# A change to a kernel

A Trainium2 kernel in Tile for eight cores. Each change is traced through the code before it is run; then its result is given, and at the end why.

## The kernel

This version passes the check below.

~~~python
import ml_dtypes
import numpy as np
import concourse.bass as bass
from concourse import mybir
from concourse.replica_groups import get_cc_xor_peer_info
BF = mybir.dt.bfloat16
F32 = mybir.dt.float32
AF = mybir.ActivationFunctionType
OP = mybir.AluOpType
B2 = ("core_a", "core_b")
T = 1601
NT = 13
TP = 1616
def input_shard_spec():
    return {
        "x": (B2, None, None),
        "ctx_4096": (B2, None, None),
        "mask_BxSxS2_ff0": (B2, None, None),
        "L0_xattn_wq": (None, "hbm"),
        "L0_xattn_wk": (None, "hbm"),
        "L0_xattn_wv": (None, "hbm"),
        "L0_xattn_wo": ("hbm", None),
        "L0_ffn_gate": (("core_a", "core_b", "hbm"), None),
    }
def _rope_table():
    inv = 1.0 / 10000.0 ** (np.arange(0, 128, 2, dtype=np.float64) / 128)
    ang = inv[:, None] * np.arange(T)[None, :]
    tab = np.zeros((128, 2, TP), np.float32)
    tab[:64, 0, :T] = np.cos(ang)
    tab[64:, 0, :T] = np.cos(ang)
    tab[:64, 1, :T] = -np.sin(ang)
    tab[64:, 1, :T] = np.sin(ang)
    return tab.astype(ml_dtypes.bfloat16)
def kernel(tc, ins, outs):
    nc = tc.nc
    out = outs[0]
    x = ins["x"][0]
    ctx = ins["ctx_4096"][0]
    mask = ins["mask_BxSxS2_ff0"][0]
    wq, wk, wv, wo = (ins["L0_xattn_w" + n] for n in "qkvo")
    gate = ins["L0_ffn_gate"]
    fk, fb = ins["L0_ffn_kernel"], ins["L0_ffn_bias"]
    la, lb = ins["L0_ffn_lora_A"], ins["L0_ffn_lora_B"]
    las, lbs = ins["L0_ffn_lora_A_shared"], ins["L0_ffn_lora_B_shared"]
    tab_d = nc.inline_tensor(_rope_table(), name="rope_tab")
    eye_d = nc.inline_tensor(np.eye(128).astype(ml_dtypes.bfloat16), name="eye")
    i32_d = nc.inline_tensor(np.tile(np.eye(32), (4, 1)).astype(np.float32), name="eye32")
    pid = nc.sync.partition_id()
    hb = nc.sync.snap(pid % 2)
    offs = [nc.sync.snap((1 - hb) * 128), nc.sync.snap(hb * 128)]
    with (
        tc.sbuf_pool(name="w", bufs=1) as W,
        tc.sbuf_pool(name="pp", bufs=4) as PP,
        tc.sbuf_pool(name="rp", bufs=3) as RP,
        tc.sbuf_pool(name="sm", bufs=2) as SM,
        tc.psum_pool(name="ps", bufs=2) as PS,
        tc.psum_pool(name="po", bufs=1) as PO,
    ):
        nc.scalar.preload_act_table_set("natural_log_exp_and_others")
        ctxT = W.tile([128, 4, TP], BF, name="ctxT")
        ctxl = W.tile([128, 4, 16], BF, name="ctxl")
        wk_s = W.tile([128, 4, 512], BF, name="wk_s")
        wv_s = W.tile([128, 4, 512], BF, name="wv_s")
        wq_s = W.tile([128, 4, 2048], BF, name="wq_s")
        wo_s = W.tile([128, 16, 512], BF, name="wo_s")
        x_s = W.tile([128, 2, 512], BF, name="x_s")
        tab = W.tile([128, 2, TP], BF, name="tab")
        tabq = W.tile([128, 2, 2, 128], BF, name="tabq")
        eye = W.tile([128, 128], BF, name="eye_s")
        mT = W.tile([128, 2, NT, 128], BF, name="mT")
        ml = W.tile([128, 2, 65], BF, name="ml")
        kT = W.tile([128, 4, TP], BF, name="kT")
        qT = W.tile([128, 2, 16, 128], BF, name="qT")
        V = W.tile([128, NT, 4, 129], BF, name="V")
        S = W.tile([128, 2, 16], F32, name="S")
        nc.scalar.dma_start(out=wk_s[:], in_=wk.rearrange("(c p) n -> p c n", p=128))
        nc.sync.dma_start_transpose(ctxT[:, :, 0:512], ctx[0:512, :])
        nc.scalar.dma_start(out=tab[:], in_=tab_d[:])
        nc.sync.dma_start_transpose(ctxT[:, :, 512:1024], ctx[512:1024, :])
        nc.sync.dma_start_transpose(ctxT[:, :, 1024:1600], ctx[1024:1600, :])
        nc.sync.dma_start_transpose(ctxl[:], ctx[1585:1601, :])
        nc.vector.tensor_copy(ctxT[:, :, 1600:1601], ctxl[:, :, 15:16])
        for h in range(2):
            nc.sync.dma_start(out=x_s[:, h, :], in_=x[bass.ds(offs[h], 128), :])
        nc.gpsimd.dma_start(out=eye[:], in_=eye_d[:])
        for g in range(4):
            nc.scalar.dma_start(
                out=wq_s[:, :, g * 512 : g * 512 + 512],
                in_=wq[:, g * 512 : g * 512 + 512].rearrange("(c p) n -> p c n", p=128),
            )
        nc.gpsimd.dma_start(out=wv_s[:], in_=wv.rearrange("(c p) n -> p c n", p=128))
        for h in range(2):
            nc.sync.dma_start(out=tabq[:, :, h, :], in_=tab_d[:, :, bass.ds(offs[h], 128)])
            nc.sync.dma_start_transpose(mT[:, h, 0:12, :], mask[bass.ds(offs[h], 128), 0:1536])
            nc.sync.dma_start(out=ml[:, h, :], in_=mask[bass.ds(offs[h], 128), 1536:1601])
        nc.gpsimd.dma_start(out=wo_s[:], in_=wo.rearrange("(c p) n -> p c n", p=128))
        nc.gpsimd.memset(V[:, :, :, 128:129], 1.0)
        eps = W.tile([128, 1], F32, name="eps")
        nc.vector.memset(eps[:], 1e-5)
        def layernorm(src, dst):
            st = SM.tile([128, 6], F32, name="bn_st")
            mv = SM.tile([128, 2], F32, name="bn_mv")
            rs = SM.tile([128, 1], F32, name="bn_rs")
            nc.vector.bn_stats(st[:], src)
            nc.vector.bn_aggr(mv[:], st[:])
            nc.scalar.activation(rs[:], mv[:, 1:2], AF.Ln, bias=eps[:])
            nc.scalar.activation(rs[:], rs[:], AF.Exp, scale=-0.5)
            nc.vector.tensor_scalar(dst, src, mv[:, 0:1], rs[:], OP.subtract, OP.mult)
        for h in range(4):
            for b0, n in ((0, 1024), (1024, T - 1024)):
                ps = PS.tile([128, 1024], F32, name="s")
                for s0 in range(0, n, 512):
                    m = min(512, n - s0)
                    for c in range(4):
                        nc.tensor.matmul(
                            ps[:, s0 : s0 + m],
                            wk_s[:, c, h * 128 : h * 128 + 128],
                            ctxT[:, c, b0 + s0 : b0 + s0 + m],
                            start=c == 0,
                            stop=c == 3,
                        )
                sl = slice(b0, b0 + n)
                raw = RP.tile([128, 1024], BF, name="raw")
                sw = RP.tile([128, 1024], BF, name="sw")
                nc.scalar.copy(raw[:, 0:n], ps[:, 0:n])
                nc.sync.dma_start(out=sw[0:64, 0:n], in_=raw[64:128, 0:n])
                nc.sync.dma_start(out=sw[64:128, 0:n], in_=raw[0:64, 0:n])
                nc.vector.tensor_tensor(kT[:, h, sl], raw[:, 0:n], tab[:, 0, sl], OP.mult)
                nc.vector.tensor_tensor(sw[:, 0:n], sw[:, 0:n], tab[:, 1, sl], OP.mult)
                nc.vector.tensor_tensor(kT[:, h, sl], kT[:, h, sl], sw[:, 0:n], OP.add)
        xn = W.tile([128, 2, 512], BF, name="xn")
        xT = W.tile([128, 4, 2, 128], BF, name="xT")
        for h in range(2):
            layernorm(x_s[:, h, :], xn[:, h, :])
        pt = PO.tile([128, 4, 2, 128], BF, name="m")
        for h in range(2):
            for c in range(4):
                nc.tensor.transpose(pt[:, c, h, :], xn[:, h, c * 128 : c * 128 + 128], eye[:])
        nc.vector.tensor_copy(xT[:], pt[:])
        for g in range(4):
            ps = PS.tile([128, 4, 2, 128], F32, name="s")
            for j in range(4):
                for c in range(4):
                    nc.tensor.matmul(
                        ps[:, j, :, :],
                        wq_s[:, c, (4 * g + j) * 128 : (4 * g + j) * 128 + 128],
                        xT[:, c, :, :],
                        start=c == 0,
                        stop=c == 3,
                    )
            sl = slice(4 * g, 4 * g + 4)
            raw = RP.tile([128, 2, 4, 128], BF, name="raw")
            sw = RP.tile([128, 2, 4, 128], BF, name="sw")
            nc.scalar.copy(raw[:], ps[:].rearrange("p j h n -> p h j n"))
            nc.sync.dma_start(out=sw[0:64], in_=raw[64:128])
            nc.sync.dma_start(out=sw[64:128], in_=raw[0:64])
            cs = tabq[:, 0].unsqueeze(2).broadcast_to([128, 2, 4, 128])
            sn = tabq[:, 1].unsqueeze(2).broadcast_to([128, 2, 4, 128])
            nc.vector.tensor_tensor(qT[:, :, sl, :], raw[:], cs, OP.mult)
            nc.vector.tensor_tensor(sw[:], sw[:], sn, OP.mult)
            nc.vector.tensor_tensor(qT[:, :, sl, :], qT[:, :, sl, :], sw[:], OP.add)
        pm = PO.tile([128, 2, 128], BF, name="m")
        for h in range(2):
            nc.tensor.transpose(pm[0:65, h, :], ml[:, h, :], eye[:])
        nc.scalar.activation(mT[0:65, :, 12, :], pm[0:65], AF.Exp)
        for h in range(2):
            nc.scalar.activation(mT[:, h, 0:12, :], mT[:, h, 0:12, :], AF.Exp)
        for t in range(0, NT, 2):
            ps = PS.tile([128, 2, 512], F32, name="s")
            tt = [u for u in (t, t + 1) if u < NT]
            n = 128 if t < 12 else 65
            for j, u in enumerate(tt):
                for c in range(4):
                    nc.tensor.matmul(
                        ps[0:n, j, :],
                        ctxT[:, c, u * 128 : u * 128 + n],
                        wv_s[:, c, :],
                        start=c == 0,
                        stop=c == 3,
                    )
            for j, u in enumerate(tt):
                src = ps[0:n, j, :].rearrange("p (g d) -> p g d", g=4)
                if j == 0:
                    nc.scalar.copy(V[0:n, u, :, 0:128], src)
                else:
                    nc.vector.tensor_copy(V[0:n, u, :, 0:128], src)
        weff = W.tile([128, 4, 512], BF, name="weff")
        fk_s = W.tile([128, 4, 512], BF, name="fk_s")
        bias_b = W.tile([128, 512], BF, name="bias_b")
        nc.gpsimd.dma_start(out=fk_s[:], in_=fk.rearrange("(c p) n -> p c n", p=128))
        nc.gpsimd.dma_start(out=bias_b[:], in_=fb[:].unsqueeze(0).broadcast_to([128, 512]))
        a_s = W.tile([128, 4, 512], BF, name="a_s")
        nc.gpsimd.dma_start(out=a_s[:], in_=la[:, :, :].flatten().rearrange("(c p i) -> p c i", p=128, i=512))
        ab = W.tile([64, 512], BF, name="ab")
        nc.gpsimd.dma_start(out=ab[32:64, :], in_=las[:, :])
        b_s = W.tile([128, 4, 16, 32], BF, name="b_s")
        for c in range(4):
            nc.gpsimd.dma_start(out=b_s[:, c], in_=lb[:, c * 128 : c * 128 + 128, :].rearrange("n o r -> o n r"))
        bcat = W.tile([128, 4, 64], BF, name="bcat")
        nc.gpsimd.dma_start(out=bcat[:, :, 32:64], in_=lbs[:, :].rearrange("(c o) r -> o c r", o=128))
        gb = W.tile([128, 16], BF, name="gb")
        nc.gpsimd.dma_start(out=gb[:], in_=gate[:, :].broadcast_to([128, 16]))
        i32 = W.tile([128, 32], F32, name="i32_s")
        nc.gpsimd.dma_start(out=i32[:], in_=i32_d[:])
        gcol = W.tile([128, 4], BF, name="gcol")
        for n4 in range(4):
            nc.gpsimd.dma_start(
                out=gcol[n4 * 32 : n4 * 32 + 32, :],
                in_=gate[0].rearrange("(c n) -> n c", n=4)[n4 : n4 + 1, :].broadcast_to([32, 4]),
            )
        sel = W.tile([128, 4, 32], BF, name="sel")
        for c in range(4):
            nc.vector.tensor_scalar(sel[:, c, :], i32[:], gcol[:, c : c + 1], None, OP.mult)
        pa = PO.tile([128, 512], F32, name="m")
        for c in range(4):
            nc.tensor.matmul(pa[0:32, :], sel[:, c, :], a_s[:, c, :], start=c == 0, stop=c == 3)
        nc.scalar.copy(ab[0:32, :], pa[0:32, :])
        bw = W.tile([128, 4, 16, 32], F32, name="bw")
        for c in range(4):
            nc.gpsimd.tensor_tensor(
                bw[:, c], b_s[:, c], gb[:].unsqueeze(2).broadcast_to([128, 16, 32]), OP.mult
            )
        beff = W.tile([128, 4, 32], F32, name="beff")
        for c in range(4):
            nc.vector.reduce_sum(beff[:, c, :], bw[:, c].rearrange("p n r -> p r n"), axis=mybir.AxisListType.X)
        nc.vector.tensor_copy(bcat[:, :, 0:32], beff[:])
        pb = PO.tile([128, 4, 128], BF, name="m")
        for c in range(4):
            nc.tensor.transpose(pb[0:64, c, :], bcat[:, c, :], eye[:])
        bT = W.tile([64, 512], BF, name="bT")
        nc.vector.tensor_copy(bT[:], pb[0:64].rearrange("p c n -> p (c n)"))
        for c in range(4):
            pw = PO.tile([128, 512], F32, name="m")
            nc.tensor.matmul(pw[:], ab[:, c * 128 : c * 128 + 128], bT[:], start=True, stop=True)
            nc.vector.tensor_tensor(weff[:, c, :], pw[:], fk_s[:, c, :], OP.add)
        recv = W.tile([128, 512], BF, name="recv")
        gath = W.tile([128, 8, 512], BF, name="gath")
        part = W.tile([128, 512], BF, name="part")
        y_s = W.tile([128, 512], BF, name="y_s")
        def attention(hf):
            acc = PO.tile([128, 512], F32, name="acc")
            for g in range(4):
                o = PO.tile([128, 2, 512], F32, name="o")
                ov = o[:, :, 0:258].rearrange("p b (j e) -> p b j e", e=129)
                for t in range(0, NT, 2):
                    tt = [u for u in (t, t + 1) if u < NT]
                    n, k = (128, 2) if t < 12 else (65, 1)
                    st = PS.tile([128, 2, 512], F32, name="s")
                    for j, u in enumerate(tt):
                        nc.tensor.matmul(
                            st[0:n, j, :],
                            kT[:, g, u * 128 : u * 128 + n],
                            qT[:, hf, 4 * g : 4 * g + 4, :],
                            start=True,
                            stop=True,
                        )
                    p = PP.tile([128, 2, 4, 128], BF, name="p")
                    nc.scalar.activation(
                        p[0:n, 0:k], st[0:n, 0:k, :].rearrange("p j (h q) -> p j h q", h=4), AF.Exp, scale=128.0**-0.5
                    )
                    nc.vector.tensor_tensor(
                        p[0:n, 0:k],
                        p[0:n, 0:k],
                        mT[0:n, hf, t : t + k, :].unsqueeze(2).broadcast_to([n, k, 4, 128]),
                        OP.mult,
                    )
                    for j, u in enumerate(tt):
                        for h in range(4):
                            nc.tensor.matmul(
                                ov[:, h // 2, h % 2, :],
                                p[0:n, j, h, :],
                                V[0:n, u, g, :],
                                start=u == 0 and h % 2 == 0,
                                stop=u == 12,
                                skip_group_check=True,
                            )
                r = SM.tile([128, 2, 2], F32, name="r")
                ss = S[:, hf, 4 * g : 4 * g + 4].rearrange("p (b j) -> p b j", b=2)
                nc.vector.tensor_copy(ss, ov[:, :, :, 128])
                nc.vector.reciprocal(r[:], ss)
                on = SM.tile([128, 2, 2, 128], BF, name="on")
                nc.vector.tensor_tensor(
                    on[:], ov[:, :, :, 0:128], r[:].unsqueeze(3).broadcast_to([128, 2, 2, 128]), OP.mult
                )
                po = PO.tile([128, 4, 128], BF, name="m")
                for h in range(4):
                    nc.tensor.transpose(po[:, h, :], on[:, h // 2, h % 2, :], eye[:])
                oT = SM.tile([128, 4, 128], BF, name="oT")
                nc.vector.tensor_copy(oT[:], po[:])
                for h in range(4):
                    nc.tensor.matmul(
                        acc[:], oT[:, h, :], wo_s[:, 4 * g + h, :], start=g == 0 and h == 0, stop=g == 3 and h == 3
                    )
            return acc
        groups = [list(range(8))]
        acc = attention(0)
        nc.scalar.copy(part[:], acc[:])
        with tc.collective(replica_groups=groups, shared_outs=[recv[:], gath[:]], sems=2) as cc:
            for arm in tc.SwitchCoreId([mybir.EngineType.Pool]):
                peer = get_cc_xor_peer_info(arm.logical, 1, node_id_4=arm.node_id_4)
                cc.remote_dma(
                    recv[:],
                    part[:],
                    remote_sem=cc.sems[0],
                    pid=peer.peer_pid,
                    routing_id=peer.peer_routing_id,
                    dma_engine_mask=peer.peer_dma_mask,
                )
                nd = bin(peer.peer_dma_mask).count("1")
                cc.wait_inc(cc.sems[0], nd, acquire=[recv[:]])
            acc = attention(1)
            xr = W.tile([128, 512], F32, name="xr")
            nc.vector.tensor_tensor(xr[:], x_s[:, 1, :], recv[:], OP.add)
            x1 = W.tile([128, 512], F32, name="x1")
            nc.vector.tensor_tensor(x1[:], acc[:], xr[:], OP.add)
            x1n = W.tile([128, 512], BF, name="x1n")
            layernorm(x1[:], x1n[:])
            nc.gpsimd.tensor_tensor(x1[:], x1[:], bias_b[:], OP.add)
            pf = PO.tile([128, 4, 128], BF, name="m")
            for c in range(4):
                nc.tensor.transpose(pf[:, c, :], x1n[:, c * 128 : c * 128 + 128], eye[:])
            x1T = W.tile([128, 4, 128], BF, name="x1T")
            nc.vector.tensor_copy(x1T[:], pf[:])
            py = PO.tile([128, 512], F32, name="acc")
            for c in range(4):
                nc.tensor.matmul(py[:], x1T[:, c, :], weff[:, c, :], start=c == 0, stop=c == 3)
            nc.vector.tensor_tensor(y_s[:], py[:], x1[:], OP.add)
            for arm in tc.SwitchCoreId([mybir.EngineType.Pool]):
                r = arm.logical % 8
                if r:
                    peer = get_cc_xor_peer_info(arm.logical, r, node_id_4=arm.node_id_4)
                    cc.remote_dma(
                        gath[:, r, :],
                        y_s[:],
                        remote_sem=cc.sems[1],
                        pid=peer.peer_pid,
                        routing_id=peer.peer_routing_id,
                        dma_engine_mask=peer.peer_dma_mask,
                    )
                else:
                    total = sum(
                        bin(get_cc_xor_peer_info(arm.logical + s, s, node_id_4=arm.node_id_4).peer_dma_mask).count("1")
                        for s in range(1, 8)
                    )
                    cc.wait_inc(cc.sems[1], total, acquire=[gath[:]])
            of = out[:, :, :].flatten().rearrange("(r p f) -> p r f", r=8, p=128)
            nc.sync.dma_start(out=of[:, 0, :], in_=y_s[:])
            pid0 = nc.sync.partition_id()
            with tc.If(pid0 == 0):
                nc.sync.dma_start(out=of[:, 1:8, :], in_=gath[:, 1:8, :])
~~~

## The check

Each version is built for the chip and then run in the instruction-level simulator with its race detector on. The run must end, and the outputs must be finite and agree with the reference within bounds. A version can fail by a data race, a semaphore race, a deadlock, NaN or inf, wrong values, a read of memory that it has not written, or a refusal by the build. The simulator fills memory that was never written with NaN and refuses most reads of bytes that still belong to an earlier tile. Tile gives a tile its slot at its first write; tiles of one tag take their slots in the order in which the code first writes them, while other ready work may be reordered; a deadlock over slots is found when the kernel is built.

## Change 1, to the kernel above

~~~diff
--- before.py
+++ after.py
@@ -54,7 +54,9 @@
         tc.sbuf_pool(name="rp", bufs=3) as RP,
         tc.sbuf_pool(name="sm", bufs=2) as SM,
         tc.psum_pool(name="ps", bufs=2) as PS,
-        tc.psum_pool(name="po", bufs=1) as PO,
+        tc.psum_pool(name="po", bufs=3) as POO,
+        tc.psum_pool(name="pm", bufs=1) as PO,
+        tc.manual_schedule(engines={mybir.EngineType.PE, mybir.EngineType.SP}),
     ):
         nc.scalar.preload_act_table_set("natural_log_exp_and_others")
         ctxT = W.tile([128, 4, TP], BF, name="ctxT")
@@ -74,26 +76,27 @@
         V = W.tile([128, NT, 4, 129], BF, name="V")
         S = W.tile([128, 2, 16], F32, name="S")
         nc.scalar.dma_start(out=wk_s[:], in_=wk.rearrange("(c p) n -> p c n", p=128))
+        nc.scalar.dma_start(out=eye[:], in_=eye_d[:])
         nc.sync.dma_start_transpose(ctxT[:, :, 0:512], ctx[0:512, :])
-        nc.scalar.dma_start(out=tab[:], in_=tab_d[:])
         nc.sync.dma_start_transpose(ctxT[:, :, 512:1024], ctx[512:1024, :])
-        nc.sync.dma_start_transpose(ctxT[:, :, 1024:1600], ctx[1024:1600, :])
+        nc.sync.dma_start_transpose(ctxT[:, :, 1024:1536], ctx[1024:1536, :])
+        nc.sync.dma_start_transpose(ctxT[:, :, 1536:1600], ctx[1536:1600, :])
         nc.sync.dma_start_transpose(ctxl[:], ctx[1585:1601, :])
         nc.vector.tensor_copy(ctxT[:, :, 1600:1601], ctxl[:, :, 15:16])
+        nc.sync.dma_start(out=tab[:], in_=tab_d[:])
+        nc.sync.dma_start(out=wv_s[:], in_=wv.rearrange("(c p) n -> p c n", p=128))
         for h in range(2):
             nc.sync.dma_start(out=x_s[:, h, :], in_=x[bass.ds(offs[h], 128), :])
-        nc.gpsimd.dma_start(out=eye[:], in_=eye_d[:])
+            nc.sync.dma_start(out=tabq[:, :, h, :], in_=tab_d[:, :, bass.ds(offs[h], 128)])
         for g in range(4):
-            nc.scalar.dma_start(
+            nc.sync.dma_start(
                 out=wq_s[:, :, g * 512 : g * 512 + 512],
                 in_=wq[:, g * 512 : g * 512 + 512].rearrange("(c p) n -> p c n", p=128),
             )
-        nc.gpsimd.dma_start(out=wv_s[:], in_=wv.rearrange("(c p) n -> p c n", p=128))
-        for h in range(2):
-            nc.sync.dma_start(out=tabq[:, :, h, :], in_=tab_d[:, :, bass.ds(offs[h], 128)])
+        for h in range(2):
             nc.sync.dma_start_transpose(mT[:, h, 0:12, :], mask[bass.ds(offs[h], 128), 0:1536])
             nc.sync.dma_start(out=ml[:, h, :], in_=mask[bass.ds(offs[h], 128), 1536:1601])
-        nc.gpsimd.dma_start(out=wo_s[:], in_=wo.rearrange("(c p) n -> p c n", p=128))
+        nc.sync.dma_start(out=wo_s[:], in_=wo.rearrange("(c p) n -> p c n", p=128))
         nc.gpsimd.memset(V[:, :, :, 128:129], 1.0)
         eps = W.tile([128, 1], F32, name="eps")
         nc.vector.memset(eps[:], 1e-5)
@@ -106,28 +109,49 @@
             nc.scalar.activation(rs[:], mv[:, 1:2], AF.Ln, bias=eps[:])
             nc.scalar.activation(rs[:], rs[:], AF.Exp, scale=-0.5)
             nc.vector.tensor_scalar(dst, src, mv[:, 0:1], rs[:], OP.subtract, OP.mult)
-        for h in range(4):
-            for b0, n in ((0, 1024), (1024, T - 1024)):
-                ps = PS.tile([128, 1024], F32, name="s")
-                for s0 in range(0, n, 512):
-                    m = min(512, n - s0)
+        for b0 in range(0, T, 512):
+            n = min(512, T - b0)
+            sl = slice(b0, b0 + n)
+            raw = RP.tile([128, 4, 512], BF, name="raw")
+            sw = RP.tile([128, 4, 512], BF, name="sw")
+            for h in range(0, 4, 2):
+                ps = PS.tile([128, 2, 512], F32, name="s")
+                for j in range(2):
                     for c in range(4):
                         nc.tensor.matmul(
-                            ps[:, s0 : s0 + m],
-                            wk_s[:, c, h * 128 : h * 128 + 128],
-                            ctxT[:, c, b0 + s0 : b0 + s0 + m],
+                            ps[:, j, 0:n],
+                            wk_s[:, c, (h + j) * 128 : (h + j) * 128 + 128],
+                            ctxT[:, c, sl],
                             start=c == 0,
                             stop=c == 3,
                         )
-                sl = slice(b0, b0 + n)
-                raw = RP.tile([128, 1024], BF, name="raw")
-                sw = RP.tile([128, 1024], BF, name="sw")
-                nc.scalar.copy(raw[:, 0:n], ps[:, 0:n])
-                nc.sync.dma_start(out=sw[0:64, 0:n], in_=raw[64:128, 0:n])
-                nc.sync.dma_start(out=sw[64:128, 0:n], in_=raw[0:64, 0:n])
-                nc.vector.tensor_tensor(kT[:, h, sl], raw[:, 0:n], tab[:, 0, sl], OP.mult)
-                nc.vector.tensor_tensor(sw[:, 0:n], sw[:, 0:n], tab[:, 1, sl], OP.mult)
-                nc.vector.tensor_tensor(kT[:, h, sl], kT[:, h, sl], sw[:, 0:n], OP.add)
+                nc.scalar.copy(raw[:, h : h + 2, 0:n], ps[:, :, 0:n])
+            nc.gpsimd.dma_start(out=sw[0:64, :, 0:n], in_=raw[64:128, :, 0:n])
+            nc.gpsimd.dma_start(out=sw[64:128, :, 0:n], in_=raw[0:64, :, 0:n])
+            cs = tab[:, 0, sl].unsqueeze(1).broadcast_to([128, 4, n])
+            sn = tab[:, 1, sl].unsqueeze(1).broadcast_to([128, 4, n])
+            nc.vector.tensor_tensor(kT[:, :, sl], raw[:, :, 0:n], cs, OP.mult)
+            nc.vector.tensor_tensor(sw[:, :, 0:n], sw[:, :, 0:n], sn, OP.mult)
+            nc.vector.tensor_tensor(kT[:, :, sl], kT[:, :, sl], sw[:, :, 0:n], OP.add)
+        for t in range(0, NT, 2):
+            ps = PS.tile([128, 2, 512], F32, name="s")
+            tt = [u for u in (t, t + 1) if u < NT]
+            n = 128 if t < 12 else 65
+            for j, u in enumerate(tt):
+                for c in range(4):
+                    nc.tensor.matmul(
+                        ps[0:n, j, :],
+                        ctxT[:, c, u * 128 : u * 128 + n],
+                        wv_s[:, c, :],
+                        start=c == 0,
+                        stop=c == 3,
+                    )
+            for j, u in enumerate(tt):
+                src = ps[0:n, j, :].rearrange("p (g d) -> p g d", g=4)
+                if j == 0:
+                    nc.scalar.copy(V[0:n, u, :, 0:128], src)
+                else:
+                    nc.vector.tensor_copy(V[0:n, u, :, 0:128], src)
         xn = W.tile([128, 2, 512], BF, name="xn")
         xT = W.tile([128, 4, 2, 128], BF, name="xT")
         for h in range(2):
@@ -152,8 +176,8 @@
             raw = RP.tile([128, 2, 4, 128], BF, name="raw")
             sw = RP.tile([128, 2, 4, 128], BF, name="sw")
             nc.scalar.copy(raw[:], ps[:].rearrange("p j h n -> p h j n"))
-            nc.sync.dma_start(out=sw[0:64], in_=raw[64:128])
-            nc.sync.dma_start(out=sw[64:128], in_=raw[0:64])
+            nc.gpsimd.dma_start(out=sw[0:64], in_=raw[64:128])
+            nc.gpsimd.dma_start(out=sw[64:128], in_=raw[0:64])
             cs = tabq[:, 0].unsqueeze(2).broadcast_to([128, 2, 4, 128])
             sn = tabq[:, 1].unsqueeze(2).broadcast_to([128, 2, 4, 128])
             nc.vector.tensor_tensor(qT[:, :, sl, :], raw[:], cs, OP.mult)
@@ -165,136 +189,149 @@
         nc.scalar.activation(mT[0:65, :, 12, :], pm[0:65], AF.Exp)
         for h in range(2):
             nc.scalar.activation(mT[:, h, 0:12, :], mT[:, h, 0:12, :], AF.Exp)
-        for t in range(0, NT, 2):
-            ps = PS.tile([128, 2, 512], F32, name="s")
-            tt = [u for u in (t, t + 1) if u < NT]
-            n = 128 if t < 12 else 65
-            for j, u in enumerate(tt):
-                for c in range(4):
-                    nc.tensor.matmul(
-                        ps[0:n, j, :],
-                        ctxT[:, c, u * 128 : u * 128 + n],
-                        wv_s[:, c, :],
-                        start=c == 0,
-                        stop=c == 3,
-                    )
-            for j, u in enumerate(tt):
-                src = ps[0:n, j, :].rearrange("p (g d) -> p g d", g=4)
-                if j == 0:
-                    nc.scalar.copy(V[0:n, u, :, 0:128], src)
-                else:
-                    nc.vector.tensor_copy(V[0:n, u, :, 0:128], src)
         weff = W.tile([128, 4, 512], BF, name="weff")
         fk_s = W.tile([128, 4, 512], BF, name="fk_s")
         bias_b = W.tile([128, 512], BF, name="bias_b")
-        nc.gpsimd.dma_start(out=fk_s[:], in_=fk.rearrange("(c p) n -> p c n", p=128))
-        nc.gpsimd.dma_start(out=bias_b[:], in_=fb[:].unsqueeze(0).broadcast_to([128, 512]))
+        nc.sync.dma_start(out=fk_s[:], in_=fk.rearrange("(c p) n -> p c n", p=128))
+        nc.sync.dma_start(out=bias_b[:], in_=fb[:].unsqueeze(0).broadcast_to([128, 512]))
         a_s = W.tile([128, 4, 512], BF, name="a_s")
-        nc.gpsimd.dma_start(out=a_s[:], in_=la[:, :, :].flatten().rearrange("(c p i) -> p c i", p=128, i=512))
+        nc.sync.dma_start(out=a_s[:], in_=la[:, :, :].flatten().rearrange("(c p i) -> p c i", p=128, i=512))
         ab = W.tile([64, 512], BF, name="ab")
-        nc.gpsimd.dma_start(out=ab[32:64, :], in_=las[:, :])
+        nc.sync.dma_start(out=ab[32:64, :], in_=las[:, :])
         b_s = W.tile([128, 4, 16, 32], BF, name="b_s")
         for c in range(4):
-            nc.gpsimd.dma_start(out=b_s[:, c], in_=lb[:, c * 128 : c * 128 + 128, :].rearrange("n o r -> o n r"))
+            nc.sync.dma_start(out=b_s[:, c], in_=lb[:, c * 128 : c * 128 + 128, :].rearrange("n o r -> o n r"))
         bcat = W.tile([128, 4, 64], BF, name="bcat")
-        nc.gpsimd.dma_start(out=bcat[:, :, 32:64], in_=lbs[:, :].rearrange("(c o) r -> o c r", o=128))
+        nc.sync.dma_start(out=bcat[:, :, 32:64], in_=lbs[:, :].rearrange("(c o) r -> o c r", o=128))
         gb = W.tile([128, 16], BF, name="gb")
-        nc.gpsimd.dma_start(out=gb[:], in_=gate[:, :].broadcast_to([128, 16]))
+        nc.sync.dma_start(out=gb[:], in_=gate[:, :].broadcast_to([128, 16]))
         i32 = W.tile([128, 32], F32, name="i32_s")
-        nc.gpsimd.dma_start(out=i32[:], in_=i32_d[:])
+        nc.sync.dma_start(out=i32[:], in_=i32_d[:])
         gcol = W.tile([128, 4], BF, name="gcol")
         for n4 in range(4):
-            nc.gpsimd.dma_start(
+            nc.sync.dma_start(
                 out=gcol[n4 * 32 : n4 * 32 + 32, :],
                 in_=gate[0].rearrange("(c n) -> n c", n=4)[n4 : n4 + 1, :].broadcast_to([32, 4]),
             )
         sel = W.tile([128, 4, 32], BF, name="sel")
         for c in range(4):
             nc.vector.tensor_scalar(sel[:, c, :], i32[:], gcol[:, c : c + 1], None, OP.mult)
-        pa = PO.tile([128, 512], F32, name="m")
-        for c in range(4):
-            nc.tensor.matmul(pa[0:32, :], sel[:, c, :], a_s[:, c, :], start=c == 0, stop=c == 3)
-        nc.scalar.copy(ab[0:32, :], pa[0:32, :])
-        bw = W.tile([128, 4, 16, 32], F32, name="bw")
-        for c in range(4):
-            nc.gpsimd.tensor_tensor(
-                bw[:, c], b_s[:, c], gb[:].unsqueeze(2).broadcast_to([128, 16, 32]), OP.mult
-            )
-        beff = W.tile([128, 4, 32], F32, name="beff")
-        for c in range(4):
-            nc.vector.reduce_sum(beff[:, c, :], bw[:, c].rearrange("p n r -> p r n"), axis=mybir.AxisListType.X)
-        nc.vector.tensor_copy(bcat[:, :, 0:32], beff[:])
-        pb = PO.tile([128, 4, 128], BF, name="m")
-        for c in range(4):
-            nc.tensor.transpose(pb[0:64, c, :], bcat[:, c, :], eye[:])
-        bT = W.tile([64, 512], BF, name="bT")
-        nc.vector.tensor_copy(bT[:], pb[0:64].rearrange("p c n -> p (c n)"))
-        for c in range(4):
-            pw = PO.tile([128, 512], F32, name="m")
-            nc.tensor.matmul(pw[:], ab[:, c * 128 : c * 128 + 128], bT[:], start=True, stop=True)
-            nc.vector.tensor_tensor(weff[:, c, :], pw[:], fk_s[:, c, :], OP.add)
+        def ffn_weights():
+            pa = PO.tile([128, 512], F32, name="m")
+            for c in range(4):
+                nc.tensor.matmul(pa[0:32, :], sel[:, c, :], a_s[:, c, :], start=c == 0, stop=c == 3)
+            nc.scalar.copy(ab[0:32, :], pa[0:32, :])
+            bw = W.tile([128, 4, 16, 32], F32, name="bw")
+            for c in range(4):
+                nc.gpsimd.tensor_tensor(
+                    bw[:, c], b_s[:, c], gb[:].unsqueeze(2).broadcast_to([128, 16, 32]), OP.mult
+                )
+            beff = W.tile([128, 4, 32], F32, name="beff")
+            for c in range(4):
+                nc.vector.reduce_sum(beff[:, c, :], bw[:, c].rearrange("p n r -> p r n"), axis=mybir.AxisListType.X)
+            nc.vector.tensor_copy(bcat[:, :, 0:32], beff[:])
+            pb = PO.tile([128, 4, 128], BF, name="m")
+            for c in range(4):
+                nc.tensor.transpose(pb[0:64, c, :], bcat[:, c, :], eye[:])
+            bT = W.tile([64, 512], BF, name="bT")
+            nc.vector.tensor_copy(bT[:], pb[0:64].rearrange("p c n -> p (c n)"))
+            for c in range(4):
+                pw = PO.tile([128, 512], F32, name="m")
+                nc.tensor.matmul(pw[:], ab[:, c * 128 : c * 128 + 128], bT[:], start=True, stop=True)
+                nc.vector.tensor_tensor(weff[:, c, :], pw[:], fk_s[:, c, :], OP.add)
         recv = W.tile([128, 512], BF, name="recv")
         gath = W.tile([128, 8, 512], BF, name="gath")
         part = W.tile([128, 512], BF, name="part")
         y_s = W.tile([128, 512], BF, name="y_s")
-        def attention(hf):
-            acc = PO.tile([128, 512], F32, name="acc")
-            for g in range(4):
-                o = PO.tile([128, 2, 512], F32, name="o")
-                ov = o[:, :, 0:258].rearrange("p b (j e) -> p b j e", e=129)
-                for t in range(0, NT, 2):
-                    tt = [u for u in (t, t + 1) if u < NT]
-                    n, k = (128, 2) if t < 12 else (65, 1)
-                    st = PS.tile([128, 2, 512], F32, name="s")
-                    for j, u in enumerate(tt):
+        units = [(hf, g, t) for hf in range(2) for g in range(4) for t in range(0, NT, 2)]
+        ptiles, otiles = {}, {}
+        oTs = [W.tile([128, 16, 128], BF, name="oT%d" % hf) for hf in range(2)]
+        def scores(i):
+            hf, g, t = units[i]
+            tt = [u for u in (t, t + 1) if u < NT]
+            n, k = (128, 2) if t < 12 else (65, 1)
+            st = PS.tile([128, 2, 512], F32, name="s")
+            for j, u in enumerate(tt):
+                nc.tensor.matmul(
+                    st[0:n, j, :],
+                    kT[:, g, u * 128 : u * 128 + n],
+                    qT[:, hf, 4 * g : 4 * g + 4, :],
+                    start=True,
+                    stop=True,
+                )
+            p = PP.tile([128, 2, 4, 128], BF, name="p")
+            nc.scalar.activation(
+                p[0:n, 0:k], st[0:n, 0:k, :].rearrange("p j (h q) -> p j h q", h=4), AF.Exp, scale=128.0**-0.5
+            )
+            nc.vector.tensor_tensor(
+                p[0:n, 0:k],
+                p[0:n, 0:k],
+                mT[0:n, hf, t : t + k, :].unsqueeze(2).broadcast_to([n, k, 4, 128]),
+                OP.mult,
+            )
+            ptiles[i] = p
+        def values(i):
+            hf, g, t = units[i]
+            tt = [u for u in (t, t + 1) if u < NT]
+            n = 128 if t < 12 else 65
+            if t == 0:
+                otiles[hf, g] = [POO.tile([128, 2, 129], F32, name="o") for _ in range(2)]
+            p = ptiles.pop(i)
+            for b, o in enumerate(otiles[hf, g]):
+                for j, u in enumerate(tt):
+                    for e in range(2):
                         nc.tensor.matmul(
-                            st[0:n, j, :],
-                            kT[:, g, u * 128 : u * 128 + n],
-                            qT[:, hf, 4 * g : 4 * g + 4, :],
-                            start=True,
-                            stop=True,
+                            o[:, e, :],
+                            p[0:n, j, 2 * b + e, :],
+                            V[0:n, u, g, :],
+                            start=u == 0 and e == 0,
+                            stop=u == 12,
+                            skip_group_check=True,
                         )
-                    p = PP.tile([128, 2, 4, 128], BF, name="p")
-                    nc.scalar.activation(
-                        p[0:n, 0:k], st[0:n, 0:k, :].rearrange("p j (h q) -> p j h q", h=4), AF.Exp, scale=128.0**-0.5
-                    )
+            if t == 12:
+                on = SM.tile([128, 4, 128], BF, name="on")
+                for b, o in enumerate(otiles[hf, g]):
+                    ss = S[:, hf, 4 * g + 2 * b : 4 * g + 2 * b + 2]
+                    r = SM.tile([128, 2], F32, name="r")
+                    nc.vector.tensor_copy(ss, o[:, :, 128])
+                    nc.vector.reciprocal(r[:], ss)
                     nc.vector.tensor_tensor(
-                        p[0:n, 0:k],
-                        p[0:n, 0:k],
-                        mT[0:n, hf, t : t + k, :].unsqueeze(2).broadcast_to([n, k, 4, 128]),
+                        on[:, 2 * b : 2 * b + 2, :],
+                        o[:, :, 0:128],
+                        r[:].unsqueeze(2).broadcast_to([128, 2, 128]),
                         OP.mult,
                     )
-                    for j, u in enumerate(tt):
-                        for h in range(4):
-                            nc.tensor.matmul(
-                                ov[:, h // 2, h % 2, :],
-                                p[0:n, j, h, :],
-                                V[0:n, u, g, :],
-                                start=u == 0 and h % 2 == 0,
-                                stop=u == 12,
-                                skip_group_check=True,
-                            )
-                r = SM.tile([128, 2, 2], F32, name="r")
-                ss = S[:, hf, 4 * g : 4 * g + 4].rearrange("p (b j) -> p b j", b=2)
-                nc.vector.tensor_copy(ss, ov[:, :, :, 128])
-                nc.vector.reciprocal(r[:], ss)
-                on = SM.tile([128, 2, 2, 128], BF, name="on")
-                nc.vector.tensor_tensor(
-                    on[:], ov[:, :, :, 0:128], r[:].unsqueeze(3).broadcast_to([128, 2, 2, 128]), OP.mult
-                )
-                po = PO.tile([128, 4, 128], BF, name="m")
-                for h in range(4):
-                    nc.tensor.transpose(po[:, h, :], on[:, h // 2, h % 2, :], eye[:])
-                oT = SM.tile([128, 4, 128], BF, name="oT")
-                nc.vector.tensor_copy(oT[:], po[:])
-                for h in range(4):
-                    nc.tensor.matmul(
-                        acc[:], oT[:, h, :], wo_s[:, 4 * g + h, :], start=g == 0 and h == 0, stop=g == 3 and h == 3
-                    )
-            return acc
+                otiles[hf, g] = on
+        def heads_out(hf, g):
+            on = otiles.pop((hf, g))
+            po = PO.tile([128, 4, 128], BF, name="m")
+            for h in range(4):
+                nc.tensor.transpose(po[:, h, :], on[:, h, :], eye[:])
+            nc.vector.tensor_copy(oTs[hf][:, 4 * g : 4 * g + 4, :], po[:])
+        def out_proj(hf, acc, hs):
+            for h in hs:
+                nc.tensor.matmul(acc[:], oTs[hf][:, h, :], wo_s[:, h, :], start=h == 0, stop=h == 15)
+        hooks = {}
+        for n_, (hf, g) in enumerate((hf, g) for hf in range(2) for g in range(4)):
+            if (hf, g) != (1, 3):
+                hooks.setdefault(7 * n_ + 8, []).append(lambda hf=hf, g=g: heads_out(hf, g))
+        hooks.setdefault(12, []).append(ffn_weights)
+        st8 = {}
+        def send_half():
+            acc = PO.tile([128, 512], F32, name="m")
+            out_proj(0, acc, range(16))
+            nc.vector.tensor_copy(part[:], acc[:])
+        hooks.setdefault(32, []).append(send_half)
+        def attention(lo, hi):
+            for i in range(lo, hi):
+                if i < len(units):
+                    scores(i)
+                if i >= 3:
+                    values(i - 3)
+                for f in hooks.get(i - 3, ()):
+                    f()
         groups = [list(range(8))]
-        acc = attention(0)
-        nc.scalar.copy(part[:], acc[:])
+        attention(0, 36)
         with tc.collective(replica_groups=groups, shared_outs=[recv[:], gath[:]], sems=2) as cc:
             for arm in tc.SwitchCoreId([mybir.EngineType.Pool]):
                 peer = get_cc_xor_peer_info(arm.logical, 1, node_id_4=arm.node_id_4)
@@ -308,7 +345,11 @@
                 )
                 nd = bin(peer.peer_dma_mask).count("1")
                 cc.wait_inc(cc.sems[0], nd, acquire=[recv[:]])
-            acc = attention(1)
+            attention(36, len(units) + 3)
+            acc = PO.tile([128, 512], F32, name="m")
+            out_proj(1, acc, range(12))
+            heads_out(1, 3)
+            out_proj(1, acc, range(12, 16))
             xr = W.tile([128, 512], F32, name="xr")
             nc.vector.tensor_tensor(xr[:], x_s[:, 1, :], recv[:], OP.add)
             x1 = W.tile([128, 512], F32, name="x1")
@@ -321,7 +362,7 @@
                 nc.tensor.transpose(pf[:, c, :], x1n[:, c * 128 : c * 128 + 128], eye[:])
             x1T = W.tile([128, 4, 128], BF, name="x1T")
             nc.vector.tensor_copy(x1T[:], pf[:])
-            py = PO.tile([128, 512], F32, name="acc")
+            py = PO.tile([128, 512], F32, name="m")
             for c in range(4):
                 nc.tensor.matmul(py[:], x1T[:, c, :], weff[:, c, :], start=c == 0, stop=c == 3)
             nc.vector.tensor_tensor(y_s[:], py[:], x1[:], OP.add)
~~~

### Trace

1. Hunks in order.
   - Pools: `po` with bufs=3 becomes `POO`; a new `pm` with bufs=1 becomes `PO`; `manual_schedule` covers PE and SP.
   - Loads: `eye` goes to the scalar queue; `tab`, `wv_s`, `wq_s`, `wo_s` and `tabq` go to sync; the context transpose 1024:1600 is split at 1536.
   - K: blocks of 512 columns over all four heads; `raw`/`sw` become [128,4,512]; the half swaps move to gpsimd; the V loop moves here. The Q swaps also move to gpsimd.
   - FFN loads move to sync; the FFN weight work becomes `ffn_weights()`.
   - Attention becomes `scores`, `values`, `heads_out`, `out_proj` and hooks. Tag "o" is now two tiles of [128,2,129] per group; `oT` becomes two tiles, `oT0` and `oT1`; `acc` moves to tag "m".
   - Collective: `attention(36, ...)`, then a tail of `out_proj`, `heads_out`, `out_proj`; `py` moves to tag "m".

2. PSUM banks. "s" is [128,2,512] F32, two banks, times 2 buffers = 4. "o" is 2*129*4 = 1032 bytes, padded to one bank, times 3 = 3. Everything in `PO` carries name "m": one bank, times 1 = 1. That makes 8 of 8. The tag follows `name`, since `pt`, `pa`, `pb` and others could not otherwise have shared the old budget. Space fits, and "m" has exactly one slot.

3. SBUF. The added bytes per partition are 12288 for `raw`/`sw` (2 tags, 3 buffers, 2048 to 4096 bytes) and 8192 for `oT0`/`oT1`, less 2048 for the old `oT`. The whole W pool adds up to about 164200 bytes, PP to 8192, RP to 24576 and SM to about 2150. That is about 199100 against roughly 212992 usable, leaving over 13 KB.

4. Is any K column unwritten? Blocks start at 0, 512, 1024 and 1536, with n = 512, 512, 512, 65, so columns 0..1600 are covered. `ctxT` columns 1024:1536 and 1536:1600 come from the two transposes, and column 1600 from `ctxl`. Each `ps[:, j, 0:n]` is one bank with its own `start=c == 0`. `raw[:, h : h + 2, 0:n]` is written for h = 0 and 2 before the swap DMAs read all four heads. The reads of `raw` and `sw` stay within 0:n.

5. Are the new DMA issuers legal? The Trainium skill's DMA page allows casts only from GpSimd, so the moved loads need equal dtypes. `i32_d` is float32 into F32, and `eye_d` and `tab_d` are bfloat16. The declarations of the FFN inputs are not printed; the sibling weights `wk` and `wq` already entered BF tiles over the scalar queue without a cast. All transposes remain on sync, one stream.

6. PE order against slots of "p" and "s". Iteration i issues `scores(i)`, then `values(i - 3)`. For i = 4, `p` number 4 needs the slot of number 0, whose reader `values(0)` was issued at i = 3. For i = 35, `p` 35 needs number 31, read by `values(31)` at i = 34. The score tile of i needs the exp of i-2, which needs only an older `p`. These waits all point backwards.

7. Tag "o". Group 0 takes slots 0 and 1; group 1 (unit 7) takes slot 2, then needs the slot of the first tile of group 0, which is read by the vector work at unit 6. That work depends on matmuls already issued. Accumulation: `start=u == 0 and e == 0` clears the bank, so e = 1 at u = 0 finds clear bits and overwrites; later u values add. The PSUM page's idiom of `first_mm` only on the first matmul in the bank supports this.

8. Hooks. Heads n = 0..6 run at 8, 15, 22, 29, 36, 43, 50; `ffn_weights` at 12; `send_half` at 32. `attention(0, 36)` reaches hook index 32, so `oT0` is complete after 29 and `part` is written before the collective. `attention(36, 59)` has indices 33..55, covering 36, 43 and 50. Group (1,3) ends at unit 55 and has no hook, hence the separate call in the tail.

9. Tag "m" before the tail. `heads_out` fills `po` by transposes and drains it with `tensor_copy` before another "m" tile is written. In `ffn_weights`, `pa` drains into `ab`, `pb` into `bT`, and each `pw` into `weff`; the gpsimd and vector inputs of `pb` need no later PE instruction. `send_half` writes `acc` with all 16 matmuls in one go and drains it to `part`. In each of these, the occupant's last accessor precedes the next first write.

10. Tag "m" in the tail. The lines are `acc = PO.tile([128, 512], F32, name="m")`, `out_proj(1, acc, range(12))`, `heads_out(1, 3)`, `out_proj(1, acc, range(12, 16))`. The first `out_proj` writes `acc` with h = 0..11, so `acc` takes the only "m" slot. `heads_out(1, 3)` then creates `po = PO.tile([128, 4, 128], BF, name="m")`, whose first transpose needs the same slot. Can `acc` be released first? Its remaining accessors are matmuls h = 12..15 and `nc.vector.tensor_tensor(x1[:], acc[:], xr[:], OP.add)`, both later in the code.

11. Could those accessors run before `po`? Matmul h = 12 reads `oTs[1][:, 12, :]`, written only by `nc.vector.tensor_copy(oTs[hf][:, 4 * g : 4 * g + 4, :], po[:])` with hf = 1, g = 3. That copy needs `po`. So `po` waits for the release of `acc`, the release waits for h = 12..15, and these wait for `po`. Manual PE order also places the transposes ahead of h = 12. Could `po` be first-written before `acc`? First writes of one tag follow code order, and PE is held to code order. Bufs is 1 for `PO`, so no second slot breaks the ring. The cycle is complete.

12. Remaining tail: `pf` and `py` take "m" after `acc` and `pf` respectively drain, so they add no further ring. The collective's `recv` and `gath` lines are unchanged.

13. Weighing: the slot cycle between `acc` and `po` exists on every schedule and is met while slots are being assigned, before any simulated run. The unseen FFN dtypes are only a lesser possibility. The expected result is a deadlock over the single "m" slot, found at build.

Verdict before the run: it deadlocks (chance of passing: 3 in 100).

### Result

The version deadlocked.

~~~text
concourse.bass_interp.DeadlockException: Deadlock detected!
Tile m_2481 (needed by I-2482, InstMatmult from kernel.py::309) is waiting for a slot of tag 'm' (without tag= or offset=, a tile's tag is its name) of pool 'pm' (bufs=1); all of that tag's slots are held by m_2468.
If the tiles on a line above must be live at the same time, raise bufs= for their tag or give some of them another tag.
Core 0, ins I-2483, InstMatmult from kernel.py::309 deadlocked waiting for instruction I-2482, InstMatmult from kernel.py::309 to start in instruction I-2483
Core 0, ins I-2484, InstMatmult from kernel.py::309 deadlocked waiting for instruction I-2483, InstMatmult from kernel.py::309 to start in instruction I-2484
Core 0, ins I-2486, InstTensorCopy from kernel.py::310 deadlocked waiting for instruction I-2482, InstMatmult from kernel.py::309 to complete in instruction I-2486
Core 0, ins I-2486, InstTensorCopy from kernel.py::310 deadlocked waiting for instruction I-2484, InstMatmult from kernel.py::309 to complete in instruction I-2486
Core 0, ins I-2486, InstTensorCopy from kernel.py::310 deadlocked waiting for instruction I-2485, InstMatmult 
~~~

## Trying a fix

Steps 10 and 11 found it: m_2468 is the tail's `acc`, m_2481 the `po` of `heads_out(1, 3)`, I-2482 its first transpose, I-2486 its copy. `acc` needs a slot outside tag "m"; one of the three "o" banks keeps the early `out_proj(1, acc, range(12))`.

~~~diff
--- before.py
+++ after.py
@@ -347,5 +347,5 @@
                 cc.wait_inc(cc.sems[0], nd, acquire=[recv[:]])
             attention(36, len(units) + 3)
-            acc = PO.tile([128, 512], F32, name="m")
+            acc = POO.tile([128, 512], F32, name="o")
             out_proj(1, acc, range(12))
             heads_out(1, 3)
~~~

Group (1, 3) holds two of three "o" slots; the third was drained at the end of group (1, 2), so `acc` waits only backwards. `po`, `pf` and `py` then follow one another in "m". The 2048 bytes of `acc` fill exactly one bank, so PSUM stays at 8 of 8. The remaining risk is a fault in the reordered loads or the collective that the deadlock hid, which looks small. Chance of passing: 88 in 100.

The patched version passed the check.

The pass confirms that `acc` on the third "o" slot breaks the ring; no hidden fault showed, and the patched version was not run on a chip. The patch cures the fault and keeps the early matmuls. "needs a slot outside tag "m"" is too strong: calling `heads_out(1, 3)` before the first write of `acc` would break the ring inside "m" too, giving up those matmuls' place ahead of the transposes.

## Why change 1 failed

The deciding rule, that tiles of one tag share `bufs` slots and a slot frees only after its holder's last use, comes from the message and from Tile's slot handling. Before the change `acc` had its own tag "acc" in the one-buffer pool, so `po` could take "m" while `acc` accumulated.

On a chip. The build stops while the instructions are being ordered, so no program exists and nothing reaches a chip.

The trace in hindsight. The forecast was right. Steps 10 and 11 decided it, and they hold.

Step 1 is false in "`tab`, `wv_s`, `wq_s`, `wo_s` and `tabq` go to sync": `tabq` was already loaded by `nc.sync.dma_start` and only moved earlier. The eight PSUM banks of step 2 and the hook indices 8 to 50 of step 8 recount correctly.

Step 5 rested on FFN input dtypes that are not printed. The patched version leaves those loads unchanged and passed.

To carry over. When an accumulator is moved onto the tag of a short-lived tile in a one-buffer pool, check whether a tile of that tag is first written between the accumulator's first write and its last read. If a later use of the accumulator needs that tile's result, or is held behind that tile's first write by a fixed engine order, the two wait on each other. With more buffers the same holds once every slot of the tag is held in this way.
